# A change to a kernel

A Trainium2 kernel in raw Bass. Each change is traced through the code before it is run; then its result is given, and at the end why.

## The inputs

From the reference program:

~~~python
kernel_name = 'mk_adaln_d1_jaxref_r8_0e0a1a'
~~~

The reference program's inputs, by name, type and shape:

~~~text
L0_attn_hidden_states: float32 [32, 256, 128]
L0_attn_w_q: float32 [32, 128]
L0_attn_w_k: float32 [32, 128]
L0_attn_w_v: float32 [32, 128]
L0_attn_w_o: float32 [128, 32]
L0_attn_gate: float32 [1]
L0_attn_memory: float32 [32, 32]
L0_attn_memory_norm: float32 [32]
L0_ffn_w_gate: float32 [8, 128]
L0_ffn_W1: float32 [8, 128, 512]
L0_ffn_b1: float32 [8, 512]
L0_ffn_W2: float32 [8, 512, 128]
L0_ffn_b2: float32 [8, 128]
L0_c: float32 [32, 128]
L0_wmod: float32 [128, 768]
~~~

## The kernel

This version passes the check below. Parts that the changes do not touch are left out, as marked.

~~~python
import concourse.bass as bass
from concourse import mybir
from contextlib import ExitStack
import numpy as np
def build_adaln_block(nc, A):
    f32, f16 = mybir.dt.float32, mybir.dt.float16
    i32, u32 = mybir.dt.int32, mybir.dt.uint32
    ALU, ACT, AX = mybir.AluOpType, mybir.ActivationFunctionType, mybir.AxisListType
    ds = bass.ds
    BATCH, SEQ, D = 32, 256, 128
    DM = 32
    E, FF = 8, 512
    TOK = 128
    TILES = BATCH * SEQ // TOK
    PAIRS = BATCH // 2
    PT = 4
    W = D + 1
    LN_EPS, CLIP = 1e-5, 1e-6
    GPAIRS = (4, 4, 4, 4)
    GROUPS = len(GPAIRS)
    PAIRS_TO = [sum(GPAIRS[:g + 1]) for g in range(GROUPS)]
    GT = tuple(n * PT for n in GPAIRS)
    G0 = tuple(PT * n - m for n, m in zip(PAIRS_TO, GT))
    GTM = max(GT)
    NB = E * (E - 1) // 2
    CAP = TILES * TOK + TOK
    BLOCKS = TILES + NB - 1
    NOWHERE = NB * CAP // TOK
    SLOT, SH = 2 * TOK, 2
    RING = 4
    SLOTS = (2 * BLOCKS + E) // SH
    LAG = 2 * RING
    BODY = 2 * RING
    TURNS = SLOTS // BODY
    CH = 4
    CHUNKS = TILES // CH
    YRING = 8
    LN1 = (0, 2 * PT, 6 * PT, TILES)
    NORMS = [0] + [n // PT for n in LN1[1:-1]]
    EARLY = 2
    LOOPED = 4
    ZS = 8
    ZEROS = -(-BLOCKS // ZS)
    KB = FF // 128
    ctx = ExitStack()
    with ctx:
        def sb(name, shape, dt):
            return ctx.enter_context(nc.sbuf_tensor(name, shape, dt))
        def pb(name, shape, dt):
            return ctx.enter_context(nc.psum_tensor(name, shape, dt))
        def sem(name):
            return ctx.enter_context(nc.semaphore(name))
        X = sb("X", [128, TILES * D], f32)
        GA = sb("GA", [128, BATCH * D], f32)
        ROW = sb("ROW", [128, TILES * 2 * D], f16)
# ... lines 56 to 73 left out
        MEMO = sb("MEMO", [4 * DM, PAIRS, W], f32)
        MR = sb("MR", [4 * DM, 2, W], f32)
# ... lines 76 to 84 left out
        ATT = sb("ATT", [128, 8 * PT * D], f32)
        def attention(n, m=1):
            return ATT[:, n * PT * D:(n + m) * PT * D]
        XN, HT = (attention(n, 2).rearrange("p (b c) -> p b c", b=2) for n in (0, 2))
        T1, XN2, H2T = (attention(n) for n in (4, 6, 7))
        RL = sb("RL", [128, SEQ], f32)
        EX = sb("EX", [128, SEQ], f32)
        SIG = sb("SIG", [128, 2, SEQ], f32)
        KT = sb("KT", [128, 2, SEQ], f32)
        VP = sb("VP", [128, 2, PT, W], f32)
        AM = sb("AM", [128, 2, 3 * TOK], f32)
        DN = sb("DN", [128, 8], f32)
        RC = sb("RC", [128, 8], f32)
# ... lines 98 to 100 left out
        HH = sb("HH", [128, PT * TOK], f16)
        HL = sb("HL", [128, PT * TOK], f16)
        identh = sb("identh", [128, 128], f16)
        wgh = sb("wgh", [128, 2 * E], f16)
        LGT = sb("LGT", [128, TILES * E], f32)
        RT = sb("RT", [128, 7, GTM * E], f32)
        RB = sb("RB", [128, 3, GTM * NB], f32)
        RS = sb("RS", [128, 15, GTM], f32)
        OH = sb("OH", [128, GTM * NB], f16)
        CW = sb("CW", [128, TILES, 2], f32)
        PID = sb("PID", [128, TILES], f32)
        PLACE = sb("PLACE", [128, TILES], f32)
        POSX = sb("POSX", [128, TILES], u32)
        POSY = sb("POSY", [128, TILES], u32)
# ... lines 115 to 118 left out
        QUANT = sb("QUANT", [128, NB, 3], f32)
        GRID = sb("GRID", [128, E, E, 3], f32)
        INC = sb("INC", [128, 6, E * E], f32)
        HIT = sb("HIT", [128, 4, 2, E * E], f32)
# ... lines 123 to 127 left out
        VAL = sb("VAL", [128, 4, 2], f32)
        EXPT = sb("EXPT", [1, TOK], i32)
        LOADS = sb("LOADS", [1, SH * TOK], i32)
        STORES = sb("STORES", [1, SH * TOK], i32)
        PADS = sb("PADS", [1, NB], i32)
# ... lines 133 to 135 left out
        notfirst = sb("notfirst", [128, GTM * NB], f32)
        upper = sb("upper", [128, 128], f16)
        onesh = sb("onesh", [128, 128], f16)
        WST = sb("WST", [128, 2, E * FF], f32)
        W1S, W2S = (WST[:, n, :].bitcast(f16) for n in range(2))
        WT = sb("WT", [128, 2 * FF], f32)
        WS = ROW[:].bitcast(f32)[:, TILES * D - FF:]
        YG = ROW[:].bitcast(f32)
        b1T = sb("b1T", [128, E * KB], f32)
        b2B = sb("b2B", [128, E * D], f32)
        w_bound = sb("w_bound", [128, 4], f32)
        w_bound_all = sb("w_bound_all", [128, 4], f32)
        f_scales = sb("f_scales", [128, 20], f32)
        zero = sb("zero", [128, 2 * D], f32)
        flag = sb("flag", [1, CHUNKS], f32)
        XT = WT[:].bitcast(f16).rearrange("p (r c) -> p r c", r=4)
        G = attention(0, 4).rearrange("p (r c) -> p r c", r=2)
        GH, GL = (attention(n, 2).bitcast(f16).rearrange("p (r c) -> p r c", r=2) for n in (4, 6))
        YR = VP[:].rearrange("p a b c -> p (a b c)")[:, 0:RING * SH * D].rearrange("p (r c) -> p r c", r=RING)
# ... lines 155 to 162 left out
        xbuf = nc.dram_tensor("pair_rows", [NB * CAP + TOK, 2 * D], f16).ap()
        ybuf = nc.dram_tensor("pair_out", [(BLOCKS + SH * SLOTS + 1) * TOK, 2 * D], f32).ap()
        gsc = nc.dram_tensor("gate_rows", [BATCH, 2 * D], f32).ap()
# ... lines 166 to 172 left out
        mod_mm, prep_mm, ga_mm, memo_ready, fold_ready = (sem("mod_mm"), sem("prep_mm"), sem("ga_mm"), sem("memo_ready"),
                                                            sem("fold_ready"))
        mod_ready, gr_ready, w_ready = sem("mod_ready"), sem("gr_ready"), sem("w_ready")
        ln1_var, ln1_ln, ln1_exp, ln1_ready = sem("ln1_var"), sem("ln1_ln"), sem("ln1_exp"), sem("ln1_ready")
        mr_in = [sem(f"mr_in{j}") for j in range(2)]
        bnd_ready, bnd_all, wb_ready, wb_all = sem("bnd_ready"), sem("bnd_all"), sem("wb_ready"), sem("wb_all")
        ws_scaled, ws_own, ws_high, ws_ready = sem("ws_scaled"), sem("ws_own"), sem("ws_high"), sem("ws_ready")
        xn_ready, xn_turned, hT_ready = sem("xn_ready"), sem("xn_turned"), sem("hT_ready")
        qk_done, rl_link, er_ready, sig_ready, kt_ready = (sem("qk_done"), sem("rl_link"), sem("er_ready"),
                                                           sem("sig_ready"), sem("kt_ready"))
        v_done, vp_ready, sc_done, av_done = sem("v_done"), sem("vp_ready"), sem("sc_done"), sem("av_done")
        am_ready, am_side, mem_done = sem("am_ready"), sem("am_side"), sem("mem_done")
        rc_link, rc_ready, t1_ready, t2_ready = sem("rc_link"), sem("rc_ready"), sem("t1_ready"), sem("t2_ready")
# ... lines 186 to 201 left out
        block = ctx.enter_context(nc.Block())
        def ge(eng, s, v):
            if isinstance(v, int) and v <= 0:
                return
            eng.wait_ge(s, v)
        def links(eng, s, base):
            n = [0]
            def link(ins):
                n[0] += 1
                ins.then_inc(s, 1)
                eng.wait_ge(s, base + n[0])
            return link
        def steps(eng, step, route, after={}, first_loop={}, last=lambda: None):
            for p in range(-1, 4):
                step(p, p % 2, p // 2)
                after.get(p, lambda: None)()
            for first, end, kind, g in ((0, 1, first_loop, 0), (1, 2, first_loop, None), (2, 3, {}, 1), (3, 5, {}, 2)):
                with eng.Fori(first, end) as n:
                    for k in range(2):
                        step(2 * n + 4 + k, k, n + 2, **kind)
                if g is not None:
                    route(g)
            for p in range(PAIRS - 2, PAIRS + 2):
                step(p, p % 2, p // 2)
            last()
            route(GROUPS - 1)
        def ffn_loop(eng, stages):
            offsets = [d for d, _, needs in stages if needs]
            held = [eng.alloc_register(f"expert{k}") for k in range(BODY)]
            free = max(2, -min(offsets))
            def fetch(n, lo):
                count = RING
                if isinstance(n, int):
                    count = min(count, SLOTS - BODY * n - lo)
                if count > 0:
                    eng.load(held[lo:lo + count], EXPT[0:1, ds(BODY * n + lo, count)])
            def turn(n, steps=BODY):
                static = isinstance(n, int)
                for k in range(steps):
                    if k == free:
                        fetch(n, RING)
                    if k == RING + free:
                        fetch(n + 1, 0)
                    for d, run, needs in stages:
                        t, m = BODY * n + k + d, (k + d) // RING
                        if not static or 0 <= t < SLOTS:
                            run(t, (k + d) % RING, 2 * n + m,
                                eng.snap(held[(k + d) % BODY], min_val=0, max_val=E - 1) if needs else None)
            fetch(0, 0)
            turn(0)
            with eng.Fori(1, TURNS) as n:
                turn(n)
            turn(TURNS, SLOTS - TURNS * BODY - min(d for d, _, _ in stages))
        def bisect(bounds, x):
            return sum(b <= x for b in bounds)
        def stored(k, slots):
            return len(range(k, slots, RING))
        def has(p):
            return not isinstance(p, int) or 0 <= p < PAIRS
        def product(kind, b, t, lo=0):
            o = (2 * kind + b) * 512 + t * W
            return psA[:, o + lo:o + W]
        LOCAL, MEMORY = 0, 1
        @block.sync
        def _(sp):
# ... lines 267 to 286 left out
            sp.dma_start(b1T[:], A["b1T"]).then_inc(w_in, 16)
            sp.dma_start(b2B[:], A["b2"].rearrange("(o e) d -> o (e d)", o=1).broadcast_to([128, E * D])).then_inc(w_in, 16)
            xrows = xbuf.rearrange("(n r) d -> n r d", r=TOK)
            yrows = ybuf.rearrange("r (s d) -> (r s) d", s=SH)
            taken = [sp.alloc_register(f"block{k}") for k in range(SH * RING)]
            given = [sp.alloc_register(f"rows{k}") for k in range(SH * RING)]
            def load(n, k):
                t = RING * n + k
                ge(sp, up_done, t - RING + 1)
                for h in range(SH):
                    b = sp.snap(taken[SH * k + h], min_val=0, max_val=NOWHERE)
                    sp.dma_start_transpose(XT[:, k, h * SLOT:(h + 1) * SLOT].rearrange("p (c r) -> p c r", c=2),
                                           xrows[b]).then_inc(xt_in[k], 16)
            def store(n, k):
                t = RING * n + k
                sp.wait_ge(y_ready, t + 1)
                for h in range(SH):
                    r = sp.snap(given[SH * k + h], min_val=0, max_val=SH * TOK * (BLOCKS + SH * SLOTS))
                    sp.dma_start(yrows[ds(r, SH * TOK), :].rearrange("(p s) d -> p s d", s=SH)[:, 0, :],
                                 YR[:, k, h * D:(h + 1) * D]).then_inc(y_out[k], 16)
# ... lines 307 to 313 left out
                    sp.load(given, STORES[0:1, ds(SH * RING * (n - LAG // RING), SH * RING)])
                for k in range(RING):
                    if k in loads:
                        load(n, k)
                    if k in stores:
                        store(n - LAG // RING, k)
            def clear(n):
                if n < ZEROS:
                    a, b = n * ZS, min((n + 1) * ZS, BLOCKS)
                    rows = ybuf[a * TOK:b * TOK, :].rearrange("(t p) d -> p t d", p=128)
                    sp.dma_start(rows, zero[:].rearrange("p (o d) -> p o d", o=1).broadcast_to([128, b - a, 2 * D])
                                 ).then_inc(zeroed, 16)
            sp.wait_ge(zero_ready, 1)
            blank = zero[:].bitcast(f16)[:, 0:2 * D]
            sp.dma_start(xrows[NOWHERE], blank).then_inc(nowhere_in, 16)
            for p in range(LOOPED, PAIRS):
                sp.wait_ge(fold_ready, p - EARLY + 1)
                if p > LOOPED + 1:
                    sp.wait_ge(mem_done, p - 1)
                sp.dma_start(MR[:, p % 2, :], MEMO[:, p, :]).then_inc(mr_in[p % 2], 16)
                clear(p - LOOPED)
            sp.wait_ge(ws_ready, 2 * E + 4)
            sp.wait_ge(v_done, PAIRS)
            sp.dma_start(GA[:].rearrange("p (b d) -> p b d", d=D),
                         gsc[:, D:2 * D].rearrange("(o b) d -> o b d", o=1).broadcast_to([128, BATCH, D])).then_inc(gb_in, 16)
            sp.wait_ge(pads_ready, 1)
            for p in range(0, NB, RING):
                sp.load(taken[0:RING], PADS[0:1, p:p + RING])
                for k in range(RING):
                    r = sp.snap(taken[k], min_val=0, max_val=NB * CAP - TOK)
                    sp.dma_start(xbuf[ds(r, TOK), :], blank).then_inc(padded, 16)
            sp.wait_ge(table_ready, 1)
            sp.wait_ge(zeroed, 16 * ZEROS)
            sp.wait_ge(nowhere_in, 16)
            sp.wait_ge(scattered, 16 * TILES)
            sp.wait_ge(padded, 16 * NB)
            ring(0)
# ... lines 351 to 356 left out
            with sp.Fori(0, CHUNKS) as c:
                sp.wait_ge(mixed, c + 1)
                sp.dma_start(outv[c], X[:, ds(c * CH * D, CH * D)].rearrange("p (t d) -> p t d", d=D)).then_inc(out_done, 16)
            sp.wait_ge(out_done, 16 * CHUNKS)
            for k in range(RING):
                sp.wait_ge(y_out[k], 16 * SH * stored(k, SLOTS))
        @block.gpsimd
        def _(pool):
            nc.gpsimd.memset(ones[:], 1.0).then_inc(ones_ready, 1)
            nc.gpsimd.memset(ident[:], 0.0).then_inc(ones_ready, 1)
            nc.gpsimd.memset(mask[:], 1.0).then_inc(ones_ready, 1)
            pool.wait_ge(ones_ready, 3)
            nc.gpsimd.affine_select(out=ident[:], in_=ident[:], compare_op=ALU.not_equal, fill=1.0, base=0,
                                    pattern=[[-1, 128]], channel_multiplier=1).then_inc(const_ready, 1)
            nc.gpsimd.affine_select(out=mask[:], in_=mask[:], compare_op=ALU.is_ge, fill=0.0, base=0,
                                    pattern=[[1, TOK]], channel_multiplier=-1).then_inc(const_ready, 1)
            nc.gpsimd.memset(VP[:, :, :, 0:1], 1.0).then_inc(const_ready, 1)
            pool.wait_ge(const_ready, 3)
            nc.gpsimd.tensor_copy(identh[:], ident[:]).then_inc(const_ready, 1)
            nc.gpsimd.memset(MEMO[:], 0.0).then_inc(const_ready, 1)
            nc.gpsimd.memset(zero[:], 0.0).then_inc(zero_ready, 1)
            nc.gpsimd.memset(onesh[:], 1.0).then_inc(iota_done, 1)
            nc.gpsimd.memset(upper[:], 1.0).then_inc(iota_done, 1)
            nc.gpsimd.memset(notfirst[:], 1.0).then_inc(iota_done, 1)
            io = iotaf[:].bitcast(i32)
            lists = ((iota_e, GTM * E, [[0, GTM], [1, E]], 0, 0), (iota_b, NB, [[1, NB]], 1 - NB, 0), (base, NB, [[CAP, NB]], 0, 0),
                     (fill, NB, [[CAP, NB]], 0, 0), (place_u, SH, [[1, SH]], 0, SH))
            for n, (t, size, pattern, low, up) in enumerate(lists):
                if n:
                    pool.wait_ge(iota_done, 3 + 2 * n)
                nc.gpsimd.iota(io[:, 0:size], pattern=pattern, base=low, channel_multiplier=up).then_inc(iota_done, 1)
                pool.wait_ge(iota_done, 4 + 2 * n)
                nc.gpsimd.tensor_copy(t[:], io[:, 0:size]).then_inc(iota_done, 1)
            nc.gpsimd.memset(GRID[:], 0.0).then_inc(grid_const, 1)
            nc.gpsimd.memset(side[:], 1.0).then_inc(grid_const, 1)
            nc.gpsimd.memset(later[:], 1.0).then_inc(grid_const, 1)
            pool.wait_ge(grid_const, 3)
            grid = lambda t: t[:].rearrange("p (e f) -> p e f", f=E)
            nc.gpsimd.affine_select(out=grid(side), in_=grid(side), compare_op=ALU.is_gt, fill=0.0, base=0,
# ... lines 396 to 401 left out
            nc.gpsimd.affine_select(out=nf, in_=nf, compare_op=ALU.is_gt, fill=0.0, base=0,
                                    pattern=[[0, NB], [1, GTM]], channel_multiplier=0).then_inc(route_const, 1)
            pool.wait_ge(bnd_ready, 1)
            nc.gpsimd.partition_all_reduce(bound_all[:, 0:3], bound[:, 0:3], 128, bass.bass_isa.ReduceOp.max).then_inc(bnd_all, 1)
            pool.wait_ge(bnd_all, 1)
            pool.wait_ge(ga_in, 16)
            pool.wait_ge(w_ready, 1)
            for p in range(EARLY, PAIRS):
                ge(pool, fold_ready, p - EARLY)
                for b in range(2):
                    h = slice(b * 64, b * 64 + DM)
                    nc.gpsimd.tensor_tensor(MEMO[h, p, 1:W], GA[h, (2 * p + b) * D:(2 * p + b + 1) * D], memo[h, :],
                                            ALU.mult).then_inc(memo_ready, 1)
                pool.wait_ge(memo_ready, 2 * (p - EARLY + 1))
                pair = GA[:, 2 * p * D:2 * (p + 1) * D].rearrange("p (b d) -> p b d", b=2)
                nc.gpsimd.tensor_tensor(pair, pair, wvo[:].rearrange("p (o d) -> p o d", o=1).broadcast_to([128, 2, D]),
                                        ALU.mult).then_inc(fold_ready, 1)
            pool.wait_ge(wb_ready, 1)
            nc.gpsimd.partition_all_reduce(w_bound_all[:, 0:3], w_bound[:, 0:3], 128, bass.bass_isa.ReduceOp.max).then_inc(wb_all, 1)
            pool.wait_ge(ws_ready, 1)
            for c in range(2 * E):
                w = WST[:, c // E, c % E * FF:(c % E + 1) * FF]
                parts = w.bitcast(f16)
                if c % 2:
                    wt = WS
                    nc.gpsimd.tensor_tensor(wt, w, f_scales[:, c // E:c // E + 1].broadcast_to([128, FF]),
                                            ALU.mult).then_inc(ws_own, 1)
                    pool.wait_ge(ws_own, c // 2 + 1)
                else:
                    wt = WT[:, c // 2 % 2 * FF:(c // 2 % 2 + 1) * FF]
                    pool.wait_ge(ws_scaled, c // 2 + 1)
                nc.gpsimd.tensor_copy(parts[:, 0:FF], wt).then_inc(ws_high, 1)
                pool.wait_ge(ws_high, c + 1)
                nc.gpsimd.tensor_tensor(parts[:, FF:2 * FF], wt, parts[:, 0:FF], ALU.subtract).then_inc(ws_ready, 1)
                pool.wait_ge(ws_ready, c + 5)
            def scatter(g):
                pool.wait_ge(pos_ready, g + 1)
                pool.wait_ge(row_ready, PAIRS_TO[g])
                for t in range(G0[g], G0[g] + GT[g]):
                    nc.gpsimd.indirect_dma_start(
                        xbuf, bass.IndirectOffsetOnAxis(ap=POSX[:, t:t + 1], axis=0),
                        ROW[:, t * 2 * D:(t + 1) * 2 * D], None).then_inc(scattered, 16)
            def gather(c):
                if c >= YRING:
                    pool.wait_ge(mixed, c - YRING + 1)
                for t in range(CH):
                    o, i = ((c % YRING) * CH + t) * 2 * D, c * CH + t
                    nc.gpsimd.indirect_dma_start(
                        YG[:, o:o + 2 * D], None, ybuf[0:BLOCKS * TOK, :],
                        bass.IndirectOffsetOnAxis(ap=POSY[:, i:i + 1], axis=0)).then_inc(gathered[c % 2], 16)
            def landed(c):
                pool.wait_ge(gathered[c % 2], 16 * CH * (c // 2 + 1))
                nc.gpsimd.memset(flag[:, c:c + 1], 0.0).then_inc(rows_in, 1)
            pool.wait_ge(nowhere_in, 16)
            for g in range(GROUPS):
                scatter(g)
            pool.wait_ge(scattered, 16 * TILES)
            pool.wait_ge(posy_ready, 1)
            for k in range(RING):
                pool.wait_ge(y_out[k], 16 * SH * stored(k, SLOTS))
            for c in range(CHUNKS):
                gather(c)
# ... lines 464 to 467 left out
        def _(act):
            nc.scalar.preload_act_table_set("natural_log_exp_and_others")
            act.wait_ge(c_in, 16)
            nc.scalar.activation(c_den[:], cT[:], ACT.Exp, scale=-1.0).then_inc(c_exp, 1)
            act.wait_ge(small_in, 16 * 7)
            nc.scalar.activation(gate_terms[:, 0:1], gate[:], ACT.Exp, scale=-1.0).then_inc(g_exp, 1)
            def scale_weights(n, k):
                c = 8 * n + 2 * k
                ge(act, ws_ready, c + 1)
                nc.scalar.activation(WT[:, k % 2 * FF:(k % 2 + 1) * FF], WST[:].rearrange("p n c -> p (n c)")[:, ds(c * FF, FF)],
                                     ACT.Copy, scale=f_scales[:, ds(n, 1)]).then_inc(ws_scaled, 1)
            def rows(s):
                ge(act, parts_turned, s + 1)
                nc.scalar.activation(ROW[:, ds(s * PT * 2 * D, PT * 2 * D)], psH[:].bitcast(f16), ACT.Copy).then_inc(row_ready, 1)
            def first_norm(n):
                a, b = LN1[n:n + 2]
                act.wait_ge(ln1_var, n + 1)
                nc.scalar.activation(ln1_scratch[:, a:b], ln1_scratch[:, 2 * TILES + a:2 * TILES + b], ACT.Ln).then_inc(ln1_ln, 1)
                act.wait_ge(ln1_ln, n + 1)
                nc.scalar.activation(rstd1[:, a:b], ln1_scratch[:, a:b], ACT.Exp, scale=-0.5).then_inc(ln1_exp, 1)
            first_norm(0)
            def step(p, j, half, weights=False):
                q, r = p - 1, p - 2
                if has(r):
                    ge(act, var_ready, r + 1)
                    nc.scalar.activation(rstd2[:, 1, :], rstd2[:, 0, :], ACT.Ln).then_inc(ln2_ln, 1)
                    ge(act, ln2_ln, r + 1)
                    nc.scalar.activation(rstd2[:, 2, :], rstd2[:, 1, :], ACT.Exp, scale=-0.5).then_inc(ln2_exp, 1)
                if has(p - 3):
                    rows(p - 3)
                if has(p):
                    ge(act, qk_done, p + 1)
                    ge(act, sig_ready, p)
                    nc.scalar.activation(RL[:], psQK[:, 0:SEQ], ACT.Relu, scale=-1.0).then_inc(rl_link, 1)
                    ge(act, rl_link, p + 1)
                    nc.scalar.activation(EX[:], RL[:], ACT.Exp, scale=-1.0).then_inc(er_ready, 1)
                if has(q):
                    ge(act, am_ready, q + 1)
                    nc.scalar.activation(AM[:, :, TOK:SEQ], psS.rearrange("p (b c) -> p b c", b=2)[:, :, TOK:SEQ],
                                         ACT.Copy).then_inc(am_side, 1)
                if has(r):
                    ge(act, xn2_turned, r + 1)
# ... lines 510 to 518 left out
                    ge(act, parts_turned, r)
                    nc.scalar.activation(HH[:], H2T[:], ACT.Copy).then_inc(hi_ready, 1)
                if has(p + 1):
                    if isinstance(p, int) and p + 1 in NORMS:
# ... lines 523 to 529 left out
                if has(p):
                    ge(act, sig_ready, p + 1)
                    for b in range(2):
                        last = nc.scalar.activation(KT[b * 64:b * 64 + DM, j, :], SIG[b * 64 + DM:b * 64 + 64, j, :],
                                                    ACT.Copy)
                    last.then_inc(kt_ready, 1)
                if weights:
                    scale_weights(half - 2, 2 * j)
                if has(p):
                    ge(act, v_done, p + 1)
                    ge(act, av_done, p - 1)
                    if isinstance(p, int) and p == 0:
                        act.wait_ge(const_ready, 4)
                    nc.scalar.activation(VP[:, j, :, 1:W], psV[:].rearrange("p (t d) -> p t d", d=D),
                                         ACT.Copy).then_inc(vp_ready, 1)
                if has(p + 1):
                    if isinstance(p, int) and p == -1:
                        act.wait_ge(mod_ready, 1)
                    ge(act, xn_turned, p + 2)
                    ge(act, v_done, p)
                    for b in range(2):
                        last = nc.scalar.activation(
                            HT[:, 1 - j, b * SEQ:(b + 1) * SEQ], psX[:, b * SEQ:(b + 1) * SEQ], ACT.Identity,
                            bias=modT[:, ds(2 * (p + 1) + b, 1)], scale=modT[:, ds(BATCH + 2 * (p + 1) + b, 1)])
                    last.then_inc(hT_ready, 1)
                if weights:
                    scale_weights(half - 2, 2 * j + 1)
            def route(g):
                ge(act, z_ready, g + 1)
                nc.scalar.activation(RT[:, 1, :], RT[:, 0, :], ACT.Exp).then_inc(ez_ready, 1)
            def last_rows():
                act.wait_ge(ws_ready, 2 * E + 4)
                rows(PAIRS - 1)
            steps(act, step, route, {0: lambda: first_norm(1), 1: lambda: first_norm(2), 3: lambda: act.wait_ge(ln1_ready, 3)},
                  first_loop={"weights": True}, last=last_rows)
            def gelu(t, k, n, e):
                ge(act, up_done, t + 1)
                ge(act, glow_ready, t - 1)
                for m in range(KB):
                    last = nc.scalar.activation(G[:, k % 2, m * SLOT:(m + 1) * SLOT],
                                                psU[k % 2][m // 2][:, m % 2 * SLOT:(m % 2 + 1) * SLOT],
                                                ACT.Gelu, bias=b1T[:, ds(e * KB + m, 1)], scale=f_scales[:, 2:3])
                last.then_inc(g_ready, 1)
            act.wait_ge(ws_ready, 2 * E + 4)
            act.wait_ge(table_ready, 1)
            ffn_loop(act, ((0, gelu, True),))
        TOP, TINY = 2.0 ** 14, 2.0 ** -40
        def pow2(link, out, x):
            link(nc.vector.tensor_scalar(out.bitcast(i32), x.bitcast(i32), 0x7F800000, None, ALU.bitwise_and))
        @block.vector
        def _(dve):
# ... lines 581 to 586 left out
            def moments(link, sv, mean, d, v):
                link(nc.vector.tensor_tensor(mean, sv[:, 1, :], sv[:, 4, :], ALU.add))
                link(nc.vector.tensor_tensor(d, sv[:, 1, :], sv[:, 4, :], ALU.subtract))
                link(nc.vector.tensor_tensor(v, sv[:, 2, :], sv[:, 5, :], ALU.add))
                link(nc.vector.tensor_scalar(mean, mean, 0.5, None, ALU.mult))
                link(nc.vector.scalar_tensor_tensor(out=d, in0=d, scalar=0.25, in1=d, op0=ALU.mult, op1=ALU.mult))
                link(nc.vector.tensor_scalar(v, v, 1.0 / D, LN_EPS, ALU.mult, ALU.add))
                return nc.vector.tensor_tensor(v, v, d, ALU.add)
            def newton(link, y, v, a):
                link(nc.vector.scalar_tensor_tensor(out=a, in0=y, scalar=-0.5, in1=v, op0=ALU.mult, op1=ALU.mult))
                link(nc.vector.tensor_tensor(a, a, y, ALU.mult))
                return nc.vector.scalar_tensor_tensor(out=y, in0=a, scalar=1.5, in1=y, op0=ALU.add, op1=ALU.mult)
            def statistics(n):
                a, b = LN1[n:n + 2]
                for t in range(a, b):
                    if t % 8 == 0:
                        dve.wait_ge(x_in[t // 8], 16)
                    last = nc.vector.bn_stats(stats1[:, t * 6:t * 6 + 6], X[:, t * D:t * D + D])
                link(last)
                sv = stats1[:, 6 * a:6 * b].rearrange("p (t k) -> p k t", k=6)
                moments(link, sv, mean1[:, a:b], m[1][:, a:b], m[2][:, a:b]).then_inc(ln1_var, 1)
            def refine(n):
                a, b = LN1[n:n + 2]
                dve.wait_ge(ln1_exp, n + 1)
                link(newton(link, rstd1[:, a:b], m[2][:, a:b], m[3][:, a:b]))
                nc.vector.scalar_tensor_tensor(out=shift1[:, a:b], in0=mean1[:, a:b], scalar=-1.0, in1=rstd1[:, a:b],
                                               op0=ALU.mult, op1=ALU.mult).then_inc(ln1_ready, 1)
# ... lines 614 to 617 left out
            nc.vector.tensor_reduce(bound[:, 0:1], modT[:, 3 * BATCH:4 * BATCH], AX.X, ALU.max,
                                    apply_absolute_value=True).then_inc(mod_ready, 1)
            nc.vector.tensor_reduce(bound[:, 1:2], modT[:, 4 * BATCH:5 * BATCH], AX.X, ALU.max,
                                    apply_absolute_value=True)
# ... lines 622 to 630 left out
            dve.wait_ge(prep_mm, 1)
            nc.vector.tensor_reduce(bound[:, 2:3], wgT[:], AX.X, ALU.max, apply_absolute_value=True).then_inc(bnd_ready, 1)
            dve.wait_ge(g_exp, 1)
            link(nc.vector.tensor_scalar(gate_terms[:, 0:1], gate_terms[:, 0:1], 1.0, None, ALU.add))
# ... lines 635 to 648 left out
                last = nc.vector.tensor_tensor(
                    MEMO[h, 0:EARLY, 1:W], psH[h, 0:2 * EARLY * D].rearrange("p (n b d) -> p b n d", b=2, d=D)[:, b],
                    memo[h, :].rearrange("p (o d) -> p o d", o=1).broadcast_to([DM, EARLY, D]), ALU.mult)
            last.then_inc(w_ready, 1)
            def norm(out, x, mean, rstd):
                return nc.vector.tensor_scalar(out, x, mean, rstd, ALU.subtract, ALU.mult)
            def step(p, j, half):
                q, r = p - 1, p - 2
                dens = psA[:].rearrange("p (k c) -> p k c", k=4)[:, :, 0:W + 1:W]
                def inverse(kind, n):
                    d, c = (t[:, 4 * kind:4 * kind + 4] for t in (DN, RC))
                    nc.vector.tensor_scalar(d.rearrange("p (k t) -> p k t", k=2), dens[:, 2 * kind:2 * kind + 2], CLIP, None,
                                            ALU.max).then_inc(rc_link, 1)
                    ge(dve, rc_link, n)
                    nc.vector.reciprocal(c, d).then_inc(rc_ready, 1)
                    ge(dve, rc_ready, n)
# ... lines 665 to 696 left out
                if has(r):
                    ge(dve, hi_ready, r + 1)
                    nc.vector.tensor_tensor(HL[:], H2T[:], HH[:], ALU.subtract).then_inc(lo_ready, 1)
                if has(q):
                    ge(dve, av_done, q + 1)
# ... lines 702 to 715 left out
                    ge(dve, stats_link, q + 1)
                    nc.vector.tensor_scalar(rstd2[:, 0, :], meanvar2[:, :, 1], LN_EPS, None, ALU.add).then_inc(var_ready, 1)
                if has(r):
                    ge(dve, lg_done, r + 1)
                    nc.vector.tensor_scalar(LGT[:, ds(r * PT * E, PT * E)], psQK[:, SEQ:SEQ + PT * E], x_scales[:, 4:5], None,
                                            ALU.mult).then_inc(lgt_ready, 1)
            route_link = links(dve, route_step, 0)
            def route(g):
                link = route_link
                gt, first, n = GT[g], G0[g], GT[g] * E
                flat = lambda k: RT[:, k, 0:n]
                te = lambda k: flat(k).rearrange("p (t e) -> p t e", e=E)
                row = lambda k: RS[:, k, 0:gt]
                wide = lambda k: row(k).rearrange("p (t o) -> p t o", o=1).broadcast_to([128, gt, E])
                tb = lambda ap: ap[:, 0:gt * NB].rearrange("p (t b) -> p t b", b=NB)
                bt = lambda ap: ap[:, 0:gt * NB].rearrange("p (b t) -> p b t", t=gt)
                turned = lambda ap: ap[:, 0:gt * NB].rearrange("p (b t) -> p t b", t=gt)
                tt, ts, stt = nc.vector.tensor_tensor, nc.vector.tensor_scalar, nc.vector.scalar_tensor_tensor
                lg = LGT[:, first * E:(first + gt) * E].rearrange("p (t e) -> p t e", e=E)
                dve.wait_ge(lgt_ready, PAIRS_TO[g])
                dve.wait_ge(route_const, 2)
                link(nc.vector.tensor_reduce(row(0), lg, AX.X, ALU.max))
                tt(te(0), lg, wide(0), ALU.subtract).then_inc(z_ready, 1)
                ge(dve, ez_ready, g + 1)
                nc.vector.tensor_reduce(row(1), te(1), AX.X, ALU.add)
                def best(src, top, first_of, mask_=None):
                    link(nc.vector.tensor_reduce(row(top), te(src), AX.X, ALU.max))
                    link(tt(te(4), te(src), wide(top), ALU.is_equal))
                    link(stt(out=flat(5), in0=flat(4), scalar=-float(E), in1=iota_e[:, 0:n], op0=ALU.mult, op1=ALU.add))
                    link(nc.vector.tensor_reduce(row(first_of), te(5), AX.X, ALU.min))
                    if mask_ is not None:
                        link(tt(te(mask_), te(5), wide(first_of), ALU.is_equal))
                best(1, 3, 5, 2)
                nc.vector.reciprocal(row(2), row(1))
                link(stt(out=flat(6), in0=flat(2), scalar=-2.0, in1=flat(1), op0=ALU.mult, op1=ALU.add))
                best(6, 4, 6)
                tt(row(7), row(5), row(6), ALU.min)
                tt(row(8), row(5), row(6), ALU.max)
                tt(row(9), row(5), row(6), ALU.is_lt)
                link(tt(row(10), row(3), row(4), ALU.subtract))
                stt(out=row(11), in0=row(7), scalar=3.0, in1=row(7), op0=ALU.add, op1=ALU.mult)
                link(tt(row(12), row(9), row(10), ALU.mult))
                pid = PID[:, first:first + gt]
                tt(row(13), row(12), row(4), ALU.add)
                tt(row(14), row(3), row(12), ALU.subtract)
                link(stt(out=pid, in0=row(11), scalar=-0.5, in1=row(8), op0=ALU.mult, op1=ALU.add))
                tt(tb(OH), pid.rearrange("p (t o) -> p t o", o=1).broadcast_to([128, gt, NB]),
                   iota_b[:].rearrange("p (o b) -> p o b", o=1).broadcast_to([128, gt, NB]), ALU.is_equal).then_inc(choice_ready, 1)
                for k in range(2):
                    tt(CW[:, first:first + gt, k], row(13 + k), row(2), ALU.mult)
                ge(dve, rank_done, g + 1)
                a, b, c = (RB[:, k, :] for k in range(3))
                link(nc.vector.tensor_copy(bt(a), psH[:, 0:gt * NB].rearrange("p (t b) -> p b t", b=NB)))
                link(nc.vector.tensor_tensor_scan(b[:, 0:gt * NB], notfirst[:, 0:gt * NB], a[:, 0:gt * NB], 0.0, ALU.mult, ALU.add))
                link(tt(a[:, 0:gt * NB], b[:, 0:gt * NB], a[:, 0:gt * NB], ALU.subtract))
                link(tt(bt(c), bt(a), fill[:].rearrange("p (b o) -> p b o", o=1).broadcast_to([128, NB, gt]), ALU.add))
                fill_o = fill[:].rearrange("p (b o) -> p b o", o=1)
                tt(fill_o, fill_o, bt(b)[:, :, gt - 1:gt], ALU.add)
                tt(tb(a), psV[:, 0:gt * NB].rearrange("p (t b) -> p t b", b=NB), turned(c), ALU.add).then_inc(rbase_link, 1)
                ge(dve, rbase_link, g + 1)
                link(tt(tb(b), tb(a), tb(OH), ALU.mult))
                link(nc.vector.tensor_reduce(PLACE[:, first:first + gt], tb(b), AX.X, ALU.add))
                nc.vector.tensor_copy(POSX[:, first:first + gt], PLACE[:, first:first + gt]).then_inc(pos_ready, 1)
            def tables():
                link = links(dve, table_step, 0)
# ... lines 781 to 849 left out
                last.then_inc(posy_ready, 1)
            def route_or_tables(g):
                route(g)
                if g == GROUPS - 1:
                    tables()
            def scales():
                dve.wait_ge(bnd_all, 1)
                link(nc.vector.scalar_tensor_tensor(out=x_scales[:, 1:2], in0=bound_all[:, 1:2], scalar=12.0, in1=bound_all[:, 0:1],
# ... lines 858 to 869 left out
                nc.vector.scalar_tensor_tensor(out=wgh[:, E:2 * E], in0=wgT[:], scalar=x_scales[:, 9:10], in1=wgh[:, 0:E],
                                               op0=ALU.mult, op1=ALU.subtract).then_inc(bnd_all, 1)
            def weight_bounds():
                dve.wait_ge(w_in, 64)
                for n in range(2):
                    nc.vector.tensor_reduce(w_bound[:, n:n + 1], WST[:, n, :], AX.X, ALU.max, apply_absolute_value=True)
                nc.vector.tensor_reduce(w_bound[:, 2:3], b1T[:], AX.X, ALU.max, apply_absolute_value=True).then_inc(wb_ready, 1)
            def weight_scales():
                dve.wait_ge(wb_all, 1)
                link(nc.vector.tensor_scalar(f_scales[:, 5:7], w_bound_all[:, 0:2], TINY, None, ALU.max))
# ... lines 880 to 888 left out
                nc.vector.scalar_tensor_tensor(out=f_scales[:, 4:5], in0=f_scales[:, 10:11], scalar=TOP ** -2, in1=f_scales[:, 11:12],
                                               op0=ALU.mult, op1=ALU.mult).then_inc(ws_ready, 4)
            def other_statistics():
                statistics(1)
                refine(1)
            def last_statistics():
                refine(2)
                weight_bounds()
            steps(dve, step, route_or_tables, {-1: scales, 0: other_statistics, 1: lambda: statistics(2), 2: last_statistics, 3: weight_scales})
            def split(t, k, n, e):
                ge(dve, g_ready, t + 1)
                ge(dve, down_done, t - 1)
                nc.vector.tensor_scalar(GH[:, k % 2, :], G[:, k % 2, :], f_scales[:, 3:4], None, ALU.mult).then_inc(ghigh_ready, 1)
                ge(dve, ghigh_ready, t + 1)
                nc.vector.scalar_tensor_tensor(out=GL[:, k % 2, :], in0=G[:, k % 2, :], scalar=f_scales[:, 3:4],
                                               in1=GH[:, k % 2, :], op0=ALU.mult, op1=ALU.subtract).then_inc(glow_ready, 1)
            def rows(t, k, n, e):
                ge(dve, down_done, t + 1)
                ge(dve, y_out[k], 16 * SH * n)
                halves = lambda ap: ap.rearrange("p (h d) -> p h d", h=SH)
                bias = b2B[:, ds(e * D, D)].rearrange("p (o d) -> p o d", o=1).broadcast_to([128, SH, D])
                nc.vector.scalar_tensor_tensor(out=halves(YR[:, k, :]), in0=halves(psD[k % 2][:, 0:SH * D]),
                                               scalar=f_scales[:, 4:5], in1=bias, op0=ALU.mult, op1=ALU.add).then_inc(y_ready, 1)
            def mix(c, place, part):
                y = YG[:, ds(place * 2 * CH * D, 2 * CH * D)].rearrange("p (t k d) -> p t k d", k=2, t=CH)
# ... lines 914 to 937 left out
        def _(pe):
# ... lines 939 to 949 left out
            mm(psV[:, D:2 * D], memT[:], woT[:], start=True, stop=True)
            mm(psV[:, 256:257], ones[0:DM, :], mn2[0:DM, :], start=True, stop=True).then_inc(prep_mm, 1)
            pe.wait_ge(const_ready, 4)
            pe.wait_ge(gr_ready, 1)
# ... lines 954 to 957 left out
            def step(p, j, half):
# ... lines 959 to 1022 left out
                if has(p):
# ... lines 1024 to 1032 left out
                    if not isinstance(p, int) or p >= LOOPED:
                        pe.wait_ge(mr_in[j], 16 * (half - LOOPED // 2 + 1))
                    elif p >= EARLY:
                        pe.wait_ge(memo_ready, 2 * (p - EARLY + 1))
# ... lines 1037 to 1040 left out
                    last.then_inc(mem_done, 1)
            def route(g):
                pe.wait_ge(choice_ready, g + 1)
                pe.wait_ge(vp_ready, min(PAIRS, PAIRS_TO[g] + 2))
                pe.wait_ge(row_ready, PAIRS_TO[g])
                n = GT[g] * NB
                mm(psV[:, 0:n], upper[:], OH[:, 0:n], start=True, stop=True)
                mm(psH[:, 0:n], onesh[:], OH[:, 0:n], start=True, stop=True).then_inc(rank_done, 1)
                pe.wait_ge(rbase_link, g + 1)
            steps(pe, step, route)
            def up(t, k, n, e):
                ge(pe, xt_in[k], 16 * SH * (n + 1))
                ge(pe, g_ready, t - 1)
                for m in range(KB):
                    o = psU[k % 2][m // 2][:, m % 2 * SLOT:(m % 2 + 1) * SLOT]
                    for c, (a, b) in enumerate(((0, 0), (0, 1), (1, 0))):
                        last = mm(o, W1S[:, ds(e * 2 * FF + a * FF + m * 128, 128)], XT[:, k, :].rearrange("p (h c r) -> p c h r", h=SH, c=2)[:, b],
                                  start=(c == 0), stop=(c == 2))
                last.then_inc(up_done, 1)
            def down(t, k, n, e):
                ge(pe, glow_ready, t + 1)
                ge(pe, y_ready, t - 1)
                for h in range(SH):
                    for m in range(KB):
                        i = m * SLOT + h * TOK
                        for c, (a, b) in enumerate(((GH, 0), (GH, 1), (GL, 0))):
                            last = mm(psD[k % 2][:, h * D:(h + 1) * D], a[:, k % 2, i:i + TOK],
                                      W2S[:, ds(e * 2 * FF + b * FF + m * D, D)],
                                      start=(m == 0 and c == 0), stop=(m == KB - 1 and c == 2))
                last.then_inc(down_done, 1)
            pe.wait_ge(ws_ready, 2 * E + 4)
            pe.wait_ge(lgt_ready, PAIRS)
            pe.wait_ge(row_ready, PAIRS)
            pe.wait_ge(t2_ready, PAIRS)
            pe.wait_ge(val_ready, 1)
            for h in range(SH):
                nc.tensor.transpose(psX[0:1, h * TOK:(h + 1) * TOK], VAL[:, 1, h:h + 1], ident[:])
# ... lines 1078 to 1081 left out
def kernel(**inputs):
# ... lines 1083 to 1101 left out
    A = {k: nc.dram_tensor("in_" + k, v.shape, mybir.dt.float32, kind="ExternalInput").ap() for k, v in arrays.items()}
    A["out"] = nc.dram_tensor("out", (8192, 128), mybir.dt.float32, kind="ExternalOutput").ap()
# ... lines 1104 to 1107 left out
~~~

## The check

Each version is built for the chip and then run in the instruction-level simulator with its race detector on. The run must end, and the outputs must be finite and agree with the reference within bounds. A version can fail by a data race, a semaphore race, a deadlock, NaN or inf, wrong values, a read of memory that it has not written, or a refusal by the build. The simulator fills memory that was never written with NaN and refuses most reads of bytes that still belong to an earlier tile. The race detector takes semaphore waits and drains, with what follows from them, as order. Queue order serves between TensorE's matmuls and transposes, except in the row-tile case below; on another engine it does not order a compute instruction's write after an earlier compute instruction's read, whatever the distance. It also counts as data races, when nothing orders them, two engines on one PSUM bank and 32-partition quadrant, reads included; two matmuls from different row tiles of one tiling mode into one bank and quadrant; and two Pool instructions in which different Q7 cores both read or both write the same 16 partitions, the cores being counted from each operand's start partition. A wait on an engine's compute instruction covers its earlier compute instructions. Most reads of SBUF or PSUM bytes last written under another tensor's name are refused, padding included.

## Change 1, to the kernel above

~~~diff
--- before.py
+++ after.py
@@ -139,7 +139,8 @@
         WST = sb("WST", [128, 2, E * FF], f32)
         W1S, W2S = (WST[:, n, :].bitcast(f16) for n in range(2))
         WT = sb("WT", [128, 2 * FF], f32)
-        WS = ROW[:].bitcast(f32)[:, TILES * D - FF:]
+        WP = WT[:].bitcast(f16).rearrange("p (i c) -> p i c", i=2)
+        WCHUNKS = WST[:].rearrange("p n c -> p (n c)")
         YG = ROW[:].bitcast(f32)
         b1T = sb("b1T", [128, E * KB], f32)
         b2B = sb("b2B", [128, E * D], f32)
@@ -176,7 +177,7 @@
         ln1_var, ln1_ln, ln1_exp, ln1_ready = sem("ln1_var"), sem("ln1_ln"), sem("ln1_exp"), sem("ln1_ready")
         mr_in = [sem(f"mr_in{j}") for j in range(2)]
         bnd_ready, bnd_all, wb_ready, wb_all = sem("bnd_ready"), sem("bnd_all"), sem("wb_ready"), sem("wb_all")
-        ws_scaled, ws_own, ws_high, ws_ready = sem("ws_scaled"), sem("ws_own"), sem("ws_high"), sem("ws_ready")
+        ws_ready, ws_high, ws_low, ws_moved = sem("ws_ready"), sem("ws_high"), sem("ws_low"), sem("ws_moved")
         xn_ready, xn_turned, hT_ready = sem("xn_ready"), sem("xn_turned"), sem("hT_ready")
         qk_done, rl_link, er_ready, sig_ready, kt_ready = (sem("qk_done"), sem("rl_link"), sem("er_ready"),
                                                            sem("sig_ready"), sem("kt_ready"))
@@ -211,14 +212,14 @@
                 ins.then_inc(s, 1)
                 eng.wait_ge(s, base + n[0])
             return link
-        def steps(eng, step, route, after={}, first_loop={}, last=lambda: None):
+        def steps(eng, step, route, after={}, weights=False, last=lambda: None):
             for p in range(-1, 4):
                 step(p, p % 2, p // 2)
                 after.get(p, lambda: None)()
-            for first, end, kind, g in ((0, 1, first_loop, 0), (1, 2, first_loop, None), (2, 3, {}, 1), (3, 5, {}, 2)):
+            for first, end, n_of, g in ((0, 1, 0, 0), (1, 2, 0, None), (2, 3, 1, 1), (3, 4, 1, None), (4, 5, None, 2)):
                 with eng.Fori(first, end) as n:
                     for k in range(2):
-                        step(2 * n + 4 + k, k, n + 2, **kind)
+                        step(2 * n + 4 + k, k, n + 2, **({"weights": n_of} if weights and n_of is not None else {}))
                 if g is not None:
                     route(g)
             for p in range(PAIRS - 2, PAIRS + 2):
@@ -317,6 +318,11 @@
                         load(n, k)
                     if k in stores:
                         store(n - LAG // RING, k)
+            def move(c):
+                if 0 <= c < 2 * E:
+                    for i in range(2):
+                        sp.wait_ge(ws_low, c + i + 1)
+                        sp.dma_start(WCHUNKS[:, (c + i) * FF:(c + i + 1) * FF], WT[:, i * FF:(i + 1) * FF]).then_inc(ws_moved, 16)
             def clear(n):
                 if n < ZEROS:
                     a, b = n * ZS, min((n + 1) * ZS, BLOCKS)
@@ -332,7 +338,8 @@
                     sp.wait_ge(mem_done, p - 1)
                 sp.dma_start(MR[:, p % 2, :], MEMO[:, p, :]).then_inc(mr_in[p % 2], 16)
                 clear(p - LOOPED)
-            sp.wait_ge(ws_ready, 2 * E + 4)
+                move(2 * (p - LOOPED - 1))
+            sp.wait_ge(ws_moved, 16 * 2 * E)
             sp.wait_ge(v_done, PAIRS)
             sp.dma_start(GA[:].rearrange("p (b d) -> p b d", d=D),
                          gsc[:, D:2 * D].rearrange("(o b) d -> o b d", o=1).broadcast_to([128, BATCH, D])).then_inc(gb_in, 16)
@@ -418,22 +425,6 @@
                                         ALU.mult).then_inc(fold_ready, 1)
             pool.wait_ge(wb_ready, 1)
             nc.gpsimd.partition_all_reduce(w_bound_all[:, 0:3], w_bound[:, 0:3], 128, bass.bass_isa.ReduceOp.max).then_inc(wb_all, 1)
-            pool.wait_ge(ws_ready, 1)
-            for c in range(2 * E):
-                w = WST[:, c // E, c % E * FF:(c % E + 1) * FF]
-                parts = w.bitcast(f16)
-                if c % 2:
-                    wt = WS
-                    nc.gpsimd.tensor_tensor(wt, w, f_scales[:, c // E:c // E + 1].broadcast_to([128, FF]),
-                                            ALU.mult).then_inc(ws_own, 1)
-                    pool.wait_ge(ws_own, c // 2 + 1)
-                else:
-                    wt = WT[:, c // 2 % 2 * FF:(c // 2 % 2 + 1) * FF]
-                    pool.wait_ge(ws_scaled, c // 2 + 1)
-                nc.gpsimd.tensor_copy(parts[:, 0:FF], wt).then_inc(ws_high, 1)
-                pool.wait_ge(ws_high, c + 1)
-                nc.gpsimd.tensor_tensor(parts[:, FF:2 * FF], wt, parts[:, 0:FF], ALU.subtract).then_inc(ws_ready, 1)
-                pool.wait_ge(ws_ready, c + 5)
             def scatter(g):
                 pool.wait_ge(pos_ready, g + 1)
                 pool.wait_ge(row_ready, PAIRS_TO[g])
@@ -471,11 +462,11 @@
             nc.scalar.activation(c_den[:], cT[:], ACT.Exp, scale=-1.0).then_inc(c_exp, 1)
             act.wait_ge(small_in, 16 * 7)
             nc.scalar.activation(gate_terms[:, 0:1], gate[:], ACT.Exp, scale=-1.0).then_inc(g_exp, 1)
-            def scale_weights(n, k):
-                c = 8 * n + 2 * k
-                ge(act, ws_ready, c + 1)
-                nc.scalar.activation(WT[:, k % 2 * FF:(k % 2 + 1) * FF], WST[:].rearrange("p n c -> p (n c)")[:, ds(c * FF, FF)],
-                                     ACT.Copy, scale=f_scales[:, ds(n, 1)]).then_inc(ws_scaled, 1)
+            def weights_high(c, n):
+                for i in range(2):
+                    ge(act, ws_moved, 16 * (c + i - 1))
+                    nc.scalar.activation(WP[:, i, 0:FF], WCHUNKS[:, ds((c + i) * FF, FF)], ACT.Copy,
+                                         scale=f_scales[:, n:n + 1]).then_inc(ws_high, 1)
             def rows(s):
                 ge(act, parts_turned, s + 1)
                 nc.scalar.activation(ROW[:, ds(s * PT * 2 * D, PT * 2 * D)], psH[:].bitcast(f16), ACT.Copy).then_inc(row_ready, 1)
@@ -486,7 +477,7 @@
                 act.wait_ge(ln1_ln, n + 1)
                 nc.scalar.activation(rstd1[:, a:b], ln1_scratch[:, a:b], ACT.Exp, scale=-0.5).then_inc(ln1_exp, 1)
             first_norm(0)
-            def step(p, j, half, weights=False):
+            def step(p, j, half, weights=None):
                 q, r = p - 1, p - 2
                 if has(r):
                     ge(act, var_ready, r + 1)
@@ -533,8 +524,9 @@
                         last = nc.scalar.activation(KT[b * 64:b * 64 + DM, j, :], SIG[b * 64 + DM:b * 64 + 64, j, :],
                                                     ACT.Copy)
                     last.then_inc(kt_ready, 1)
-                if weights:
-                    scale_weights(half - 2, 2 * j)
+                if weights is not None:
+                    act.wait_ge(ws_ready, 4)
+                    weights_high(4 * half - 8 + 2 * j, weights)
                 if has(p):
                     ge(act, v_done, p + 1)
                     ge(act, av_done, p - 1)
@@ -552,16 +544,13 @@
                             HT[:, 1 - j, b * SEQ:(b + 1) * SEQ], psX[:, b * SEQ:(b + 1) * SEQ], ACT.Identity,
                             bias=modT[:, ds(2 * (p + 1) + b, 1)], scale=modT[:, ds(BATCH + 2 * (p + 1) + b, 1)])
                     last.then_inc(hT_ready, 1)
-                if weights:
-                    scale_weights(half - 2, 2 * j + 1)
             def route(g):
                 ge(act, z_ready, g + 1)
                 nc.scalar.activation(RT[:, 1, :], RT[:, 0, :], ACT.Exp).then_inc(ez_ready, 1)
             def last_rows():
-                act.wait_ge(ws_ready, 2 * E + 4)
                 rows(PAIRS - 1)
             steps(act, step, route, {0: lambda: first_norm(1), 1: lambda: first_norm(2), 3: lambda: act.wait_ge(ln1_ready, 3)},
-                  first_loop={"weights": True}, last=last_rows)
+                  weights=True, last=last_rows)
             def gelu(t, k, n, e):
                 ge(act, up_done, t + 1)
                 ge(act, glow_ready, t - 1)
@@ -570,7 +559,6 @@
                                                 psU[k % 2][m // 2][:, m % 2 * SLOT:(m % 2 + 1) * SLOT],
                                                 ACT.Gelu, bias=b1T[:, ds(e * KB + m, 1)], scale=f_scales[:, 2:3])
                 last.then_inc(g_ready, 1)
-            act.wait_ge(ws_ready, 2 * E + 4)
             act.wait_ge(table_ready, 1)
             ffn_loop(act, ((0, gelu, True),))
         TOP, TINY = 2.0 ** 14, 2.0 ** -40
@@ -652,7 +640,13 @@
             last.then_inc(w_ready, 1)
             def norm(out, x, mean, rstd):
                 return nc.vector.tensor_scalar(out, x, mean, rstd, ALU.subtract, ALU.mult)
-            def step(p, j, half):
+            def weights_low(c, n):
+                for i in range(2):
+                    ge(dve, ws_high, c + i + 1)
+                    nc.vector.scalar_tensor_tensor(out=WP[:, i, FF:2 * FF], in0=WCHUNKS[:, ds((c + i) * FF, FF)],
+                                                   scalar=f_scales[:, n:n + 1], in1=WP[:, i, 0:FF], op0=ALU.mult,
+                                                   op1=ALU.subtract).then_inc(ws_low, 1)
+            def step(p, j, half, weights=None):
                 q, r = p - 1, p - 2
                 dens = psA[:].rearrange("p (k c) -> p k c", k=4)[:, :, 0:W + 1:W]
                 def inverse(kind, n):
@@ -719,6 +713,8 @@
                     ge(dve, lg_done, r + 1)
                     nc.vector.tensor_scalar(LGT[:, ds(r * PT * E, PT * E)], psQK[:, SEQ:SEQ + PT * E], x_scales[:, 4:5], None,
                                             ALU.mult).then_inc(lgt_ready, 1)
+                if weights is not None:
+                    weights_low(4 * half - 8 + 2 * j, weights)
             route_link = links(dve, route_step, 0)
             def route(g):
                 link = route_link
@@ -894,7 +890,7 @@
             def last_statistics():
                 refine(2)
                 weight_bounds()
-            steps(dve, step, route_or_tables, {-1: scales, 0: other_statistics, 1: lambda: statistics(2), 2: last_statistics, 3: weight_scales})
+            steps(dve, step, route_or_tables, {-1: scales, 0: other_statistics, 1: lambda: statistics(2), 2: last_statistics, 3: weight_scales}, weights=True)
             def split(t, k, n, e):
                 ge(dve, g_ready, t + 1)
                 ge(dve, down_done, t - 1)
@@ -1068,7 +1064,7 @@
                                       W2S[:, ds(e * 2 * FF + b * FF + m * D, D)],
                                       start=(m == 0 and c == 0), stop=(m == KB - 1 and c == 2))
                 last.then_inc(down_done, 1)
-            pe.wait_ge(ws_ready, 2 * E + 4)
+            pe.wait_ge(ws_moved, 16 * 2 * E)
             pe.wait_ge(lgt_ready, PAIRS)
             pe.wait_ge(row_ready, PAIRS)
             pe.wait_ge(t2_ready, PAIRS)
~~~

### Trace

1. Hunks in order.
 - `WS` (a view into `ROW`) is dropped. `WP`, an f16 view of `WT`, and `WCHUNKS`, a flat f32 view of `WST`, are new.
 - Semaphores `ws_scaled` and `ws_own` go; `ws_low` and `ws_moved` come.
 - `steps` takes `weights`; the trips 3..5 are split into (3,4) and (4,5).
 - sync gets `move(c)`, called as `move(2 * (p - LOOPED - 1))`; its `ws_ready` wait becomes `ws_moved, 16 * 2 * E`.
 - gpsimd loses the whole weight loop.
 - scalar gets `weights_high` and loses `scale_weights` and two waits for `ws_ready` 20.
 - vector gets `weights_low` at the end of `step`.
 - tensor waits for `ws_moved` 256 instead of `ws_ready` 20.

2. Views and bytes. `WT` is [128, 1024] f32, so 2048 f16; `WP` is two rows of 1024 f16. `WP[:, i, 0:FF]` is the high part and `WP[:, i, FF:2*FF]` the low part, and row i is f32 columns `i*FF:(i+1)*FF`, exactly what `move` copies. `WCHUNKS` chunk c is expert c % 8 of tensor c // 8. After the copy its f16 content is 512 high then 512 low, which matches `W1S[:, ds(e*2*FF + a*FF + m*128, 128)]`. No new SBUF is allocated.

3. Loop indices. In the Fori loops `half = n + 2`, so c = 4n + 2j. Trip n=0 gives c = 0, 2; n=1 gives 4, 6; n=2 gives 8, 10; n=3 gives 12, 14; n=4 carries no weights. `n_of` is 0 for n = 0, 1 and 1 for n = 2, 3, so chunks 0..7 use `f_scales` column 0 and 8..15 use column 1. All 16 chunks are covered, each once.

4. Are the scales written before use? scalar has `act.wait_ge(ws_ready, 4)`, and vector increments it by 4 on its last scale instruction in `weight_scales`. vector's own use follows `ge(dve, ws_high, c + i + 1)`, which follows scalar's wait, so the same-engine read is ordered too. The middle of `weight_scales` is left out and is unchanged.

5. Operand legality: the activation is SBUF f32 to SBUF f16 with a [128, 1] scale. The `scalar_tensor_tensor` has two SBUF tensor inputs, both starting at partition 0, and a pointer scalar at partition 0. The values are `w*s` rounded, then `w*s - high`, as the earlier code computed. The DMA is a plain f32 copy on HWDGE, with no cast.

6. Could sync stall the MR supply? At p=5 it issues MR for pair 5, then `move(0)` waits for `ws_low` 1 and 2, from vector's step 4. Tensor's step 4 needs MR for pair 4, issued before. At p=6 MR 6 precedes `move(2)`, which needs vector's step 5, for which MR 5 is out. At p=12 `move(14)` needs step 11, and MR 11 is already out. `move(-2)` at p=4 and c ≥ 16 at p ≥ 13 do nothing. No cycle is visible in these lines.

7. Removed waits. GA is overwritten after `v_done` and `ws_moved` 256. gpsimd's fold accesses to GA precede its `wb_all`, vector waits for that before `ws_ready`, scalar waits for `ws_ready`, and the chain continues through `ws_high`, `ws_low` and the DMAs; this closes. Removing the wait in `last_rows` is sound because `WS` no longer occupies `ROW`. `XT` reuses `WT` after sync's wait for 256, which is the total of all 16 DMAs, and tensor's wait is the same total.

8. Chunk source: vector reads `WCHUNKS` chunk c+i and increments `ws_low`; `move` waits `ws_low, c + i + 1` before overwriting it. scalar read it before `ws_high`, which vector waited for. Ordered.

9. Slot reuse in `WT`. scalar waits `ge(act, ws_moved, 16 * (c + i - 1))` before it writes slot i again. For c=2, i=0 that is 16: chunk 0's copy out of slot 0 is meant. For c=2, i=1 it is 32, for c=4, i=0 it is 48, and for c=14, i=1 it is 16*14 = 224. As a count of chunks the numbers are right. Does a count of 16 name chunk 0's DMA?

10. Following that question. `move(0)` does: wait `ws_low` 1, DMA chunk 0, wait `ws_low` 2, DMA chunk 1. Both add 16 to the single `ws_moved`. sync never waits for chunk 0's DMA to finish before it issues chunk 1's. vector's step 4 gives `ws_low` 1 and 2 without consulting `ws_moved`, so both DMAs can be in flight before scalar reaches c=2 in step 5. The Trainium skill's DMA page says that completion is not FIFO per issuing engine, and that two DMAs in flight sharing one semaphore can pass a threshold meant for the first. So 16 can be reached by a mixture of the two DMAs' increments, while chunk 0's DMA is still reading slot 0.

11. Is there another order that saves it? The first write to slot 0 of c=2 is scalar's activation; its weights-path waits are `ws_ready` 4 and this one, and the other step waits concern attention values, none of which waits for a chunk DMA. sync's MR DMA for p=6 comes after these DMAs on the queue, but only tensor's step 6 waits for its `mr_in[0]`, and scalar's step 5 follows no such wait. Nothing closes it. The same pattern repeats for c = 4 to 14: for c=4, i=0 the threshold is 48 while chunk 3's DMA may already be out. The printed code elsewhere keeps in-flight copies apart with `mr_in[j]`, `xt_in[k]` and `y_out[k]`, or waits for totals; `ws_moved` does neither at this point.

12. The first trip, c=0, i=0, gives 16*(0 - 1) = -16 inside a Fori; if the value is not an int there, `ge` does not skip it. How a wait on a negative run-time value is handled is not shown; if compared as signed it passes at once, otherwise it would hang or be refused. This remains a risk, not a finding.

13. Weighing. The views, chunk cover, source overwrites and removed waits all hold. The fault on the printed lines is the intermediate wait on `ws_moved`, which increments of two unordered DMAs can meet. The write to `WT` against the DMA's read is its consequence, and the semaphore itself would be reported first. The negative wait in step 12 would come earlier in time, if there is one, but is uncertain. The forecast is a semaphore race on `ws_moved`, at scalar's wait for 16 at c=2.

Verdict before the run: it fails with a semaphore race (chance of passing: 13 in 100).

### Result

The version failed with a semaphore race.

~~~text
SemaphoreRace: Activation (I-1659) waits for semaphore $147 ws_moved >= 16, which can be met by SP (I-86) (incremented it to 16) and also by SP (I-88) (incremented it to 32): on hardware the wait may pass after either.
~~~

## Trying a fix

Steps 9 to 11 found it: Activation's `ws_moved >= 16` is the slot 0 wait at c=2, and SP's I-88, chunk 1's copy, has no completed wait after I-86, chunk 0's. One semaphore per `WT` slot makes the count name its copy, and `8 * c` also removes step 12's negative value.

~~~diff
--- before.py
+++ after.py
@@ -178,5 +178,6 @@
         mr_in = [sem(f"mr_in{j}") for j in range(2)]
         bnd_ready, bnd_all, wb_ready, wb_all = sem("bnd_ready"), sem("bnd_all"), sem("wb_ready"), sem("wb_all")
-        ws_ready, ws_high, ws_low, ws_moved = sem("ws_ready"), sem("ws_high"), sem("ws_low"), sem("ws_moved")
+        ws_ready, ws_high, ws_low = sem("ws_ready"), sem("ws_high"), sem("ws_low")
+        ws_moved = [sem(f"ws_moved{i}") for i in range(2)]
         xn_ready, xn_turned, hT_ready = sem("xn_ready"), sem("xn_turned"), sem("hT_ready")
         qk_done, rl_link, er_ready, sig_ready, kt_ready = (sem("qk_done"), sem("rl_link"), sem("er_ready"),
@@ -323,5 +324,5 @@
                     for i in range(2):
                         sp.wait_ge(ws_low, c + i + 1)
-                        sp.dma_start(WCHUNKS[:, (c + i) * FF:(c + i + 1) * FF], WT[:, i * FF:(i + 1) * FF]).then_inc(ws_moved, 16)
+                        sp.dma_start(WCHUNKS[:, (c + i) * FF:(c + i + 1) * FF], WT[:, i * FF:(i + 1) * FF]).then_inc(ws_moved[i], 16)
             def clear(n):
                 if n < ZEROS:
@@ -340,5 +341,6 @@
                 clear(p - LOOPED)
                 move(2 * (p - LOOPED - 1))
-            sp.wait_ge(ws_moved, 16 * 2 * E)
+            for i in range(2):
+                sp.wait_ge(ws_moved[i], 16 * E)
             sp.wait_ge(v_done, PAIRS)
             sp.dma_start(GA[:].rearrange("p (b d) -> p b d", d=D),
@@ -465,5 +467,5 @@
             def weights_high(c, n):
                 for i in range(2):
-                    ge(act, ws_moved, 16 * (c + i - 1))
+                    ge(act, ws_moved[i], 8 * c)
                     nc.scalar.activation(WP[:, i, 0:FF], WCHUNKS[:, ds((c + i) * FF, FF)], ACT.Copy,
                                          scale=f_scales[:, n:n + 1]).then_inc(ws_high, 1)
@@ -1065,5 +1067,6 @@
                                       start=(m == 0 and c == 0), stop=(m == KB - 1 and c == 2))
                 last.then_inc(down_done, 1)
-            pe.wait_ge(ws_moved, 16 * 2 * E)
+            for i in range(2):
+                pe.wait_ge(ws_moved[i], 16 * E)
             pe.wait_ge(lgt_ready, PAIRS)
             pe.wait_ge(row_ready, PAIRS)
~~~

Before chunk c+i, slot i has had c/2 copies, hence 16 * c/2 = 8 * c. The slot's next copy waits for `ws_low`, which follows `ws_high` and this wait, so its increment cannot interfere. Each slot totals 8 copies, so both final waits ask for 16 * E. One semaphore is added, while change 1 left their number unchanged. The remaining risk is a fault the first message hid, perhaps in left-out lines; no cycle shows in the printed ones. Chance of passing: 87 in 100.

The patched version passed the check.

The pass shows that the race on `ws_moved` is gone and that no second fault hid behind it; the patched version was not run on a chip. The patch cures the fault and keeps both copies of a pair free to overlap, at the price of one more semaphore. No run tested `8 * c` apart from the split.

## Why change 1 failed

The message reports the race, and the Trainium skill's DMA page gives the rule: completion is not FIFO, and two DMAs in flight on one semaphore can satisfy a wait meant for the first. Before the change no DMA copied split chunks out of `WT`: gpsimd wrote the parts into `WST` itself.

The result on a chip could be wrong (not run): scalar could overwrite slot 0 while the DMA still reads it, storing some of chunk 2's bytes as chunk 0. The copies may be spread over 16 DMA engines, so engines that have finished both copies can bring the count to 16 while another engine still reads for chunk 0.

The trace in hindsight. The trace's forecast was right. Steps 9 and 10 decided it, and they hold.

Step 12 left open whether there is a wait of -16 at c=0, i=0. The message names a later wait, so the negative value likely did not stop the simulator. The patched version does not have it, since its lowest value is 0. Step 4 rested partly on `weight_scales`, whose middle is left out.

To carry over. When a change hands buffer slots back through DMA completions, check whether two of those DMAs can be in flight on one semaphore. If they can, a wait for a partial count does not name which copy finished, so give each slot its own semaphore, wait for the first copy before issuing the second, or wait for the total of all the copies issued.
